# A change to a kernel

A Trainium2 kernel in raw Bass for eight cores. Each change is traced through the code before it is run; then its result is given, and at the end why.

## The inputs

From the reference program:

~~~python
kernel_name = 'mk_seq_preln_d1_jaxref_1024_888129'
def setup_inputs(seed: int = 0):
    np.random.seed(seed)
    _w = jnp.asarray
    def _L0_attn_setup():
        import jax, jax.numpy as jnp
        import numpy as np
        B, N, DIM = (2, 4096, 1024)
        H, DH, F = (16, 64, 256)
        key = jax.random.key(seed)
        ks = jax.random.split(key, 12)
        s = 1.0 / np.sqrt(DIM)
        inp = {'x': jax.random.normal(ks[0], (B, N, DIM), jnp.float32), 'Wq': jax.random.normal(ks[1], (DIM, H * DH), jnp.float32) * s, 'bq': jax.random.normal(ks[2], (H * DH,), jnp.float32) * 0.02, 'Wk': jax.random.normal(ks[3], (DIM, H * DH), jnp.float32) * s, 'bk': jax.random.normal(ks[4], (H * DH,), jnp.float32) * 0.02, 'Wv': jax.random.normal(ks[5], (DIM, H * DH), jnp.float32) * s, 'bv': jax.random.normal(ks[6], (H * DH,), jnp.float32) * 0.02, 'Wproj': jax.random.normal(ks[7], (H * DH, DIM), jnp.float32) * s, 'bproj': jax.random.normal(ks[8], (DIM,), jnp.float32) * 0.02, 'wq_feat': jax.random.normal(ks[9], (DH, F), jnp.float32) / np.sqrt(DH), 'wk_feat': jax.random.normal(ks[10], (DH, F), jnp.float32) / np.sqrt(DH)}
        return inp
    _L0_attn_in = _L0_attn_setup()
    def _L0_ffn_setup():
        import jax, jax.numpy as jnp
        import numpy as np
        D_MODEL = 1024
        D_FF = 4096
        NUM_EXPERTS = 8
        B, N = (16, 1024)
        key = jax.random.key(seed)
        ks = jax.random.split(key, 7)
        s_in = 1.0 / np.sqrt(D_MODEL)
        s_ff = 1.0 / np.sqrt(D_FF)
        return {'x': jax.random.normal(ks[0], (B, N, D_MODEL), dtype=jnp.float32), 'Wr': jax.random.uniform(ks[1], (D_MODEL, NUM_EXPERTS), jnp.float32, -s_in, s_in), 'br': jax.random.uniform(ks[2], (NUM_EXPERTS,), jnp.float32, -s_in, s_in), 'W1': jax.random.uniform(ks[3], (NUM_EXPERTS, D_MODEL, D_FF), jnp.float32, -s_in, s_in), 'b1': jax.random.uniform(ks[4], (NUM_EXPERTS, D_FF), jnp.float32, -s_in, s_in), 'W2': jax.random.uniform(ks[5], (NUM_EXPERTS, D_FF, D_MODEL), jnp.float32, -s_ff, s_ff), 'b2': jax.random.uniform(ks[6], (NUM_EXPERTS, D_MODEL), jnp.float32, -s_ff, s_ff)}
    _L0_ffn_in = _L0_ffn_setup()
    _d = {
        "L0_attn_x": _L0_attn_in["x"],
        "L0_attn_Wq": _L0_attn_in["Wq"],
        "L0_attn_bq": _L0_attn_in["bq"],
        "L0_attn_Wk": _L0_attn_in["Wk"],
        "L0_attn_bk": _L0_attn_in["bk"],
        "L0_attn_Wv": _L0_attn_in["Wv"],
        "L0_attn_bv": _L0_attn_in["bv"],
        "L0_attn_Wproj": _L0_attn_in["Wproj"],
        "L0_attn_bproj": _L0_attn_in["bproj"],
        "L0_attn_wq_feat": _L0_attn_in["wq_feat"],
        "L0_attn_wk_feat": _L0_attn_in["wk_feat"],
        "L0_ffn_Wr": _L0_ffn_in["Wr"],
        "L0_ffn_br": _L0_ffn_in["br"],
        "L0_ffn_W1": _L0_ffn_in["W1"],
        "L0_ffn_b1": _L0_ffn_in["b1"],
        "L0_ffn_W2": _L0_ffn_in["W2"],
        "L0_ffn_b2": _L0_ffn_in["b2"],
    }
    _x0 = _d["L0_attn_x"]
    _d["L0_attn_x"] = jax.random.normal(jax.random.fold_in(jax.random.key(seed), 1), (8, 8192, 1024), dtype=_x0.dtype)
    del _x0
    return _d
~~~

## The kernel

This version passes the check below. Parts that the changes do not touch are left out, as marked.

~~~python
import contextlib
import numpy as np
import ml_dtypes
import concourse.bass as bass
import concourse.mybir as mybir
from concourse.bass_utils import run_bass_kernel_spmd
F32 = mybir.dt.float32
BF16 = mybir.dt.bfloat16
I32 = mybir.dt.int32
AF = mybir.ActivationFunctionType
ALU = mybir.AluOpType
AXX = mybir.AxisListType.X
N_CORES = 8
SEQ = 8192
D = 1024
H = 16
FD = 256
DFF = 4096
NEXP = 8
TG = 512
NG = SEQ // TG
NSUB = SEQ // 128
NU = 8 * NG
TC = 256
NCT = SEQ // TC
LAG_Q = 7
LAG_N = 10
LAG_P = 18
RING = 11
NSLOT = NU + LAG_P + 8
Y_ACT = range(52, 63)
KB = 1024
SMALL0 = 16512
MAIN0 = 20352
MAIN_END = MAIN0 + 204 * KB
# ... lines 36 to 42 left out
def build_program():
    nc = bass.Bass("TRN2", target_bir_lowering=False)
    x_d = nc.dram_tensor("x", [SEQ, D], F32, kind="ExternalInput")
    wq_d = nc.dram_tensor("wq", [D, D], F32, kind="ExternalInput")
    wk_d = nc.dram_tensor("wk", [D, D], F32, kind="ExternalInput")
    wv_d = nc.dram_tensor("wv", [D, D], F32, kind="ExternalInput")
    wp_d = nc.dram_tensor("wp", [D, D], F32, kind="ExternalInput")
    bc_d = nc.dram_tensor("bcols", [128, 16], F32, kind="ExternalInput")
    bvr_d = nc.dram_tensor("bvrep", [128, D], F32, kind="ExternalInput")
    bpr_d = nc.dram_tensor("bprep", [128, D], F32, kind="ExternalInput")
    wqf_d = nc.dram_tensor("wqf", [128, FD], F32, kind="ExternalInput")
    wkf_d = nc.dram_tensor("wkf", [128, FD], F32, kind="ExternalInput")
    wr_d = nc.dram_tensor("wr", [128, 512], F32, kind="ExternalInput")
    rc_d = nc.dram_tensor("rconst", [128, 24], F32, kind="ExternalInput")
    w1_d = nc.dram_tensor("w1", [NEXP * D, DFF], F32, kind="ExternalInput")
    b1_d = nc.dram_tensor("b1", [NEXP * 128, 32], F32, kind="ExternalInput")
    w2_d = nc.dram_tensor("w2", [NEXP * DFF, D], F32, kind="ExternalInput")
    b2_d = nc.dram_tensor("b2", [NEXP, D], F32, kind="ExternalInput")
    eye_d = nc.dram_tensor("eyebf", [128, 128], BF16, kind="ExternalInput")
    eyef_d = nc.dram_tensor("eyef", [128, 128], F32, kind="ExternalInput")
    out_d = nc.dram_tensor("out", [SEQ, D], F32, kind="ExternalOutput")
    x1_scr = nc.dram_tensor("x1scr", [SEQ, D], F32, kind="Internal")
    xn_scr = nc.dram_tensor("xnscr", [NG, 128, 8, TG], BF16, kind="Internal")
    y_scr = nc.dram_tensor("yscr", [SEQ, D], BF16, kind="Internal")
    di_scr = nc.dram_tensor("discr", [2 * NG, 64, 64], F32, kind="Internal")
    ctx = contextlib.ExitStack()
    def at(name, shape, dt, off):
        return nc.alloc_sbuf_tensor_at(name, shape, dt, offset=off)
    small_at = [SMALL0]
    def small(name, shape, dt):
        n = 4 * int(np.prod(shape[1:]))
        t = at(name, shape, dt, small_at[0])
        small_at[0] += (n + 31) // 32 * 32
        assert small_at[0] <= MAIN0
        return t
    def main(name, shape, dt, kb):
        return at(name, shape, dt, MAIN0 + int(kb * KB))
    def sem(name):
        return ctx.enter_context(nc.semaphore(name))
    epscol = small("epscol", [128, 1], F32)
    eyef = small("eyef_s", [128, 128], F32)
    ones128 = small("ones128", [128, 128], F32)
    part = small("part", [128, 1], F32)
    ones32 = small("ones32", [128, 32], BF16)
    rc = small("rconst_s", [128, 24], F32)
# ... lines 88 to 100 left out
    lnv = [small(f"lnv{i}", [128, 4], F32) for i in range(2)]
    rstd = [small(f"rstd{i}", [128, 4], F32) for i in range(2)]
    bsty = small("bsty", [128, 48], F32)
    mvy = small("mvy", [128, 8], F32)
    lnvy = small("lnvy", [128, 4], F32)
    rstdy = small("rstdy", [128, 4], F32)
    nmy = small("nmy", [128, 4], F32)
    nmry = small("nmry", [128, 4], F32)
    wk = main("wk_s", [128, 8, D], BF16, 0)
    wv = main("wv_s", [128, 8, D], BF16, 16)
    wq = main("wq_s", [128, 8, D], BF16, 32)
    wp = main("wp_s", [128, 8, D], BF16, 48)
    xnT = [main(f"xnT{i}", [128, 8, TG], BF16, 64 + 8 * i) for i in range(2)]
    kT = main("kT", [128, 8, TG], BF16, 80)
    v = [main(f"v{i}", [128, 4, H, 65], BF16, 88 + 8.125 * i) for i in range(2)]
    kp = [main(f"kp{i}", [128, 2, 1024], BF16, 104.25 + 4 * i) for i in range(2)]
    ctxacc = main("ctxacc", [65, H * FD], F32, 112.25)
    xa = [main(f"xa{i}", [128, D], F32, 128.25 + 4 * i) for i in range(8)]
    xn = [main(f"xn{i}", [128, 4, D], BF16, 160.25 + 8 * i) for i in range(2)]
    bvrep = main("bvrep_s", [128, D], F32, 176.25)
    dinvb = main("dinvb", [128, 8, TG], F32, 0)
    attT = [main(f"attT{i}", [128, 8, TG], BF16, 16 + 8 * i) for i in range(2)]
    qT = main("qT", [128, 8, TG], BF16, 80)
    xb = [main(f"xb{i}", [128, D], F32, 88 + 4 * i) for i in range(8)]
    wr = main("wr_s", [128, 512], F32, 120)
    qp = [main(f"qp{i}", [128, 2048], BF16, 128.25 + 4 * i) for i in range(RING)]
    y = [main(f"y{i}", [128, D], BF16, 172.25 + 2 * i) for i in range(8)]
    b0 = 188.25
    eye = main("eye", [128, 128], BF16, b0)
    wqf = main("wqf_s", [128, FD], BF16, b0 + 0.25)
    wkf = main("wkf_s", [128, FD], BF16, b0 + 0.75)
    ctxT = main("ctxT", [128, 32, 64], BF16, b0 + 1.25)
    ks = main("ks", [128, 32, 32], BF16, b0 + 5.25)
    bprep = main("bprep_s", [128, D], F32, b0 + 7.25)
    dsb = main("dsb", [128, TG], F32, b0 + 11.25)
    dre = main("dre", [64, 64], F32, b0 + 13.25)
    drr = main("drr", [64, 64], F32, b0 + 13.5)
    w1 = main("w1_s", [128, 8, DFF], BF16, 0)
    ytc = [main(f"ytc{i}", [128, 8, TC], BF16, 64 + 4 * i) for i in range(3)]
    x1c = [main(f"x1c{i}", [128, D], F32, 76 + 4 * i) for i in range(3)]
    b2rep = main("b2rep", [128, D], F32, 88)
# ... lines 142 to 145 left out
    PF = [ctx.enter_context(nc.psum_tensor(f"pf{i}", [128, 1024], F32)) for i in range(2)]
    PK = ctx.enter_context(nc.psum_tensor("pk", [128, 512], F32))
    PV = ctx.enter_context(nc.psum_tensor("pv", [128, 512], F32))
    PC = ctx.enter_context(nc.psum_tensor("pc", [128, 512], F32))
    PT = ctx.enter_context(nc.psum_tensor("pt", [128, 512], F32))
    PTb = [b.bitcast(BF16) for b in (PT[:, :], PC[:, :], PF[1][:, 0:512], PF[1][:, 512:1024])]
    PD = PC[:, :]
    PX = [PV[:, :], PK[:, :]]
# ... lines 154 to 175 left out
    s_xst = [sem(f"s_xst{i}") for i in range(2)]
    s_kmm = sem("s_kmm")
    s_kev = sem("s_kev")
    s_vmm = sem("s_vmm")
    s_vev = sem("s_vev")
    s_kf = sem("s_kf")
    s_kexp = sem("s_kexp")
    s_ctx = sem("s_ctx")
    s_cev = sem("s_cev")
    s_ctf = sem("s_ctf")
    s_cfin = sem("s_cfin")
    s_xnl = [sem(f"s_xnl{i}") for i in range(2)]
    s_qmm = sem("s_qmm")
    s_qev = sem("s_qev")
    s_qf = sem("s_qf")
    s_qexp = sem("s_qexp")
    s_dmm = sem("s_dmm")
    s_dadd = sem("s_dadd")
    s_dre = sem("s_dre")
    s_drc = sem("s_drc")
    s_dist = sem("s_dist")
    s_dbc = [sem(f"s_dbc{i}") for i in range(2)]
    s_n = sem("s_n")
    s_att = sem("s_att")
    s_pr = sem("s_pr")
    s_xb = [sem(f"s_xb{i}") for i in range(8)]
    s_xbp = sem("s_xbp")
    s_x1 = sem("s_x1")
    s_x1st = [sem(f"s_x1st{i}") for i in range(8)]
    s_vy = sem("s_vy")
    s_rstdy = sem("s_rstdy")
    s_yd = sem("s_y_dve")
    s_ya = sem("s_y_act")
    s_nmr = sem("s_nmr")
    s_ysm = sem("s_ysm")
    s_wr = sem("s_wr")
    s_yst = [sem(f"s_yst{i}") for i in range(8)]
    s_rdve = sem("s_router_dve")
    s_rpe = sem("s_router_pe")
    s_idx = sem("s_idx")
    s_gb1 = sem("s_gb1")
    s_gb2 = sem("s_gb2")
# ... lines 218 to 226 left out
    N_CONST = 3
    def wait_y(eng, n):
        if n in Y_ACT:
            eng.wait_ge(s_ya, n - Y_ACT[0] + 1)
        elif n < Y_ACT[0]:
            eng.wait_ge(s_yd, n + 1)
        else:
            eng.wait_ge(s_yd, n + 1 - len(Y_ACT))
    def sp_prog(sp):
        def load_xa(n):
            if n >= 8:
                sp.wait_ge(s_aff, n - 7)
            sp.dma_start(out=xa[n % 8][:, :], in_=x_d[n * 128:(n + 1) * 128, :]
                         ).then_inc(s_xa[n % 8], 16)
        def load_xn(g):
            sp.wait_ge(s_xst[g % 2], 16 * (NG // 2))
            if g < 2:
                sp.wait_ge(s_vmm, 8 * (NG - 1 + g))
            else:
                sp.wait_ge(s_qmm, 8 * (g - 1))
            sp.dma_start(out=xnT[g % 2][:, :, :], in_=xn_scr[g]).then_inc(s_xnl[g % 2], 16)
        sp.dma_start(out=eye[:, :], in_=eye_d[:, :]).then_inc(s_eye, 16)
        for n in range(4):
            load_xa(n)
        sp.dma_start(out=bcols[:, :], in_=bc_d[:, :]).then_inc(s_bc, 16)
        sp.wait_ge(s_wk[1], 16)
        sp.dma_start(out=bvrep[:, :], in_=bvr_d[:, :]).then_inc(s_bv, 16)
# ... lines 254 to 258 left out
        sp.dma_start(out=bprep[:, :], in_=bpr_d[:, :]).then_inc(s_const, 16)
        sp.dma_start(out=eyef[:, :], in_=eyef_d[:, :]).then_inc(s_const, 16)
        sp.dma_start(out=rc[:, :], in_=rc_d[:, :]).then_inc(s_const, 16)
        for g in range(NG):
            if 4 <= g + 2 < NG:
                for s in range(4):
                    load_xa(4 * (g + 2) + s)
            if g < 2:
                sp.wait_ge(s_tev, 8 * (g + 1))
            else:
                for s in range(4):
                    sp.wait_ge(s_aff, 4 * g + s + 1)
                    if s == 0:
                        sp.wait_ge(s_kmm, 8 * (g - 1))
                        sp.wait_ge(s_vmm, 8 * (g - 1))
                        sp.wait_ge(s_xst[g % 2], 16 * (g // 2))
                    sp.dma_start_transpose(out=xnT[g % 2][:, :, s * 128:(s + 1) * 128],
                                           in_=xn[g % 2][:, s, :]).then_inc(s_xtr[g % 2], 16)
                sp.wait_ge(s_xtr[g % 2], 64 * (g // 2))
            sp.dma_start(out=xn_scr[g], in_=xnT[g % 2][:, :, :]).then_inc(s_xst[g % 2], 16)
        load_xn(0)
        load_xn(1)
        for u in range(NSLOT + 1):
            if u % 8 == 1 and 2 <= (u + 15) // 8 < NG:
                load_xn((u + 15) // 8)
            if u % 2 == 1 and 0 <= (u - LAG_P + 8) // 2 < NSUB:
                n = (u - LAG_P + 8) // 2
                if n < 8:
                    sp.wait_ge(s_cfin, 8)
                else:
                    wait_y(sp, n - 8)
                    sp.wait_ge(s_x1st[n % 8], 16 * (n // 8))
                sp.dma_start(out=xb[n % 8][:, :], in_=x_d[n * 128:(n + 1) * 128, :]
                             ).then_inc(s_xb[n % 8], 16)
            if u % 2 == 1 and 0 <= (u - LAG_P - 2) // 2 < NSUB:
                n = (u - LAG_P - 2) // 2
                sp.wait_ge(s_x1, 2 * n + 2)
                sp.dma_start(out=x1_scr[n * 128:(n + 1) * 128, :], in_=xb[n % 8][:, :]
                             ).then_inc(s_x1st[n % 8], 16)
            w = u - LAG_P - 6
            if w >= 0 and w % 4 < 2 and w // 4 < NSUB // 2:
                n = 2 * (w // 4) + w % 4
                wait_y(sp, n)
                sp.dma_start(out=y_scr[n * 128:(n + 1) * 128, :], in_=y[n % 8][:, :]
                             ).then_inc(s_yst[n % 8], 16)
            if u == 3:
                sp.wait_ge(s_cfin, 8)
                sp.dma_start(out=wr[:, :], in_=wr_d[:, :]).then_inc(s_wr, 16)
            if u in (NU + 9, NU + 11, NU + 13):
                if u == NU + 9:
                    sp.wait_ge(s_qmm, NU)
                    sp.wait_ge(s_qf, 2 * NU)
                load_yt(sp, (u - NU - 9) // 2)
        sp.wait_ge(s_gw1[2], 16)
        for n in range(3):
            load_x1(sp, n)
        for t in range(NCT):
# ... lines 316 to 318 left out
            for n in (2 * t, 2 * t + 1):
                sp.wait_ge(s_oc, 2 * n + 2)
                sp.dma_start(out=out_d[n * 128:(n + 1) * 128, :], in_=x1c[n % 3][:, :]
                             ).then_inc(s_ost[n % 3], 16)
                if n + 3 < NSUB:
                    sp.wait_ge(s_ost[n % 3], 16 * (n // 3 + 1))
                    load_x1(sp, n + 3)
        for i in range(3):
            sp.wait_ge(s_ost[i], 16 * len(range(i, NSUB, 3)))
    def load_yt(sp, t):
        for n in (2 * t, 2 * t + 1):
            sp.wait_ge(s_yst[n % 8], 16 * (n // 8 + 1))
        sp.dma_start_transpose(out=ytc[t % 3][:, :, :], in_=y_scr[t * TC:(t + 1) * TC, :]
                               ).then_inc(s_ytc[t % 3], 16)
    def load_x1(sp, n):
        sp.wait_ge(s_x1st[n % 8], 16 * (n // 8 + 1))
        sp.dma_start(out=x1c[n % 3][:, :], in_=x1_scr[n * 128:(n + 1) * 128, :]
                     ).then_inc(s_x1c[n % 3], 16)
    def act_prog(act):
        n_ln = [0]
        def rstd_of(s_var, n_var, var, ln, out, s_out):
            act.wait_ge(s_var, n_var)
            act.activation(ln, var, AF.Ln, bias=epscol[:, :], scale=1.0).then_inc(s_ln, 1)
            n_ln[0] += 1
            act.wait_ge(s_ln, n_ln[0])
            act.activation(out, ln, AF.Exp, bias=0.0, scale=-0.5).then_inc(s_out, 1)
        def rstd_0(s):
            rstd_of(s_va, s + 1, mv[0][:, 2 * s + 1:2 * s + 2], lnv[0][:, s:s + 1],
                    rstd[0][:, s:s + 1],
                    s_rstd)
        def rstd_a(g):
            rstd_of(s_va, 4 * (g + 1), mv[g % 2][:, 1:8:2], lnv[g % 2][:, 0:4],
                    rstd[g % 2][:, 0:4], s_rstd)
        def rstd_y(j):
            s = 2 * (j % 2)
            rstd_of(s_vy, 2 * (j + 1), mvy[:, 2 * s + 1:2 * s + 4:2], lnvy[:, s:s + 2],
                    rstdy[:, s:s + 2], s_rstdy)
        def apply_y(n):
            s = n % 4
            c = 2 * (n - Y_ACT[0])
            act.activation(nmy[:, s:s + 1], mvy[:, 2 * s:2 * s + 1], AF.Copy, bias=0.0,
                           scale=-1.0).then_inc(s_nmr, 1)
            act.wait_ge(s_rstdy, n // 2 + 1)
            act.wait_ge(s_nmr, c + 1)
            act.activation(nmry[:, s:s + 1], nmy[:, s:s + 1], AF.Identity, bias=0.0,
                           scale=rstdy[:, s:s + 1]).then_inc(s_nmr, 1)
            act.wait_ge(s_nmr, c + 2)
            act.wait_ge(s_ysm, (n - 8) // 2 + 1)
            act.wait_ge(s_yst[n % 8], 16 * (n // 8))
            act.activation(y[n % 8][:, :], xb[n % 8][:, :], AF.Identity,
                           bias=nmry[:, s:s + 1], scale=rstdy[:, s:s + 1]).then_inc(s_ya, 1)
        def d_regroup(hf):
            act.wait_ge(s_dadd, hf + 1)
            if hf >= 1:
                act.wait_ge(s_drc, hf)
            act.dma_start(out=dre[:, :],
                          in_=dsb[0:128:16, :].rearrange("h (a b) -> h a b", b=64)
                          ).then_inc(s_dre, 16)
        def d_store(hf):
            act.wait_ge(s_drc, hf + 1)
            act.dma_start(out=di_scr[hf], in_=drr[:, :]).then_inc(s_dist, 16)
        def d_spread(hf):
            h0 = 4 * (hf % 2)
            act.wait_ge(s_dist, 16 * (hf + 1))
            if hf == 0:
                act.wait_ge(s_kmm, NU)
            if hf >= 2:
                act.wait_ge(s_att, 4 * (hf - 1))
            for par in range(2):
                act.dma_start(out=dinvb[64 * par:64 * par + 64, h0:h0 + 4, :],
                              in_=di_scr[hf, 32 * par:32 * par + 32, :]
                              .rearrange("(c a) b -> c (a b)", a=8).partition_broadcast(64)
                              ).then_inc(s_dbc[hf % 2], 16)
        def t_ev(g, p):
            n, s, half = 8 * g + p, p // 2, p % 2
            act.wait_ge(s_tp, n + 1)
            act.activation(xnT[g][:, 4 * half:4 * half + 4, s * 128:(s + 1) * 128],
                           PTb[n % 4][:, 0:512].rearrange("p (c t) -> p c t", t=128),
                           AF.Copy).then_inc(s_tev, 1)
        def k_ev(g, p):
            act.wait_ge(s_kmm, 8 * g + p + 1)
            act.activation(kT[:, p, :], PK[:, :], AF.Identity, bias=bkc[:, p:p + 1], scale=1.0
                           ).then_inc(s_kev, 1)
        def k_exp(g, p):
            n = 8 * g + p
            for par in range(2):
                act.wait_ge(s_kf, 2 * n + par + 1)
                if par == 0 and n >= 2:
                    act.wait_ge(s_ctx, n - 1)
                act.activation(kp[p % 2][:, par, :], PF[par][:, :], AF.Exp).then_inc(s_kexp, 1)
        def q_ev(n):
            act.wait_ge(s_qmm, n + 1)
            act.activation(qT[:, n % 8, :], PX[(n - LAG_Q) % 2] if n >= LAG_Q else PK[:, :], AF.Identity,
                           bias=bqc[:, n % 8:n % 8 + 1], scale=1.0).then_inc(s_qev, 1)
        def q_exp(u, fc):
            act.wait_ge(s_qf, 2 * u + fc + 1)
            if fc == 0 and u >= RING:
                act.wait_ge(s_n, u - RING + 1)
            act.activation(qp[u % RING][:, fc * 1024:(fc + 1) * 1024], PF[fc][:, :], AF.Exp
                           ).then_inc(s_qexp, 1)
# ... lines 419 to 428 left out
        for p in range(8):
            t_ev(1, p)
        for g in range(NG):
            for p in range(8):
                if g == 0 and p == 1:
                    rstd_a(2)
                k_exp(g, p)
                if g + 1 < NG:
                    k_ev(g + 1, p)
                elif p >= 1:
                    if p == 1:
                        act.wait_ge(s_const, 16 * N_CONST)
                    q_ev(p - 1)
                if p == 4 and g + 3 < NG:
                    rstd_a(g + 3)
        for u in range(NSLOT + 1):
            if u + LAG_Q < NU:
                q_ev(u + LAG_Q)
            if u < NU:
                q_exp(u, 0)
                q_exp(u, 1)
            if u % 4 == 0 and 4 <= u <= NU:
                d_regroup(u // 4 - 1)
            if u % 4 == 1 and 5 <= u <= NU + 1:
                d_store((u - 5) // 4)
            if u % 4 == 2 and 6 <= u <= NU + 2:
                d_spread((u - 6) // 4)
            w = u - LAG_P - 4
            if w >= 0 and w % 4 == 0 and w < NU:
                rstd_y(w // 4)
                for n in (w // 2, w // 2 + 1):
                    if n in Y_ACT:
                        apply_y(n)
        act.wait_ge(s_gb1, 16)
        for n, (t, fc) in enumerate(F1_ORDER):
            act.wait_ge(s_f1, n + 1)
            act.activation(hb[t % 3][:, fc, :], P1[n % 4], AF.Relu, bias=b1selT[:, fc:fc + 1],
                           scale=1.0).then_inc(s_hev, 1)
    def dve_prog(dve):
        n_d = [0]
        def mark(ins):
            n_d[0] += 1
            ins.then_inc(s_d, 1)
            return n_d[0]
        def stats_a(g, s):
            n = 4 * g + s
            dve.wait_ge(s_xa[n % 8], 16 * (n // 8 + 1))
            b = 12 * s
            dve.bn_stats(bst[:, b:b + 6], xa[n % 8][:, 0:512])
            c = mark(dve.bn_stats(bst[:, b + 6:b + 12], xa[n % 8][:, 512:1024]))
            dve.wait_ge(s_d, c)
            dve.bn_aggr(mv[g % 2][:, 2 * s:2 * s + 2],
                        bst[:, b:b + 12].rearrange("p (a b) -> p a b", b=6)
                        ).then_inc(s_va, 1)
        def apply_a(g, s):
            n = 4 * g + s
            if g == 0:
                dve.wait_ge(s_rstd, s + 1)
            elif s == 0:
                dve.wait_ge(s_rstd, g + 4)
            if g in (2, 3):
                dve.wait_ge(s_tp, 8 * (g - 2) + 2 * s + 2)
            elif g >= 4 and s == 0:
                dve.wait_ge(s_xtr[g % 2], 64 * (g // 2 - 1))
            dve.tensor_scalar(xn[g % 2][:, s, :], xa[n % 8][:, :],
                              mv[g % 2][:, 2 * s:2 * s + 1], rstd[g % 2][:, s:s + 1], ALU.subtract, ALU.mult).then_inc(s_aff, 1)
        def c_acc(g, p):
            dst = ctxacc[:, p * 512:(p + 1) * 512]
            dve.wait_ge(s_ctx, 8 * g + p + 1)
            if g == 0:
                dve.tensor_copy(dst, PC[0:65, :]).then_inc(s_cev, 1)
            else:
                dve.wait_ge(s_cev, 8 * (g - 1) + p + 1)
                dve.tensor_tensor(dst, PC[0:65, :], dst, ALU.add).then_inc(s_cev, 1)
        def v_ev(g, p):
            s, half = p % 4, p // 4
            if g == 0 and p == 0:
                dve.wait_ge(s_bv, 16)
            dve.wait_ge(s_vmm, 8 * g + p + 1)
            dve.tensor_tensor(v[g % 2][:, s, half * 8:half * 8 + 8, 0:64],
                              PV[:, :].rearrange("p (a b) -> p a b", b=64),
                              bvrep[:, half * 512:half * 512 + 512]
                              .rearrange("p (a b) -> p a b", b=64), ALU.add).then_inc(s_vev, 1)
        def c_fin(p):
            pv = PT[:, 0:260].rearrange("p (a b) -> p a b", b=65)
            dve.wait_ge(s_ctf, p + 1)
            dve.tensor_copy(ctxT[:, 4 * p:4 * p + 4, :], pv[:, :, 0:64])
            dve.tensor_copy(ks[:, 4 * p:4 * p + 4, 16 * (p % 2)], pv[:, :, 64]).then_inc(s_cfin, 1)
        def att(n):
            g, p = n // 8, n % 8
            dve.wait_ge(s_n, n + 1)
            if p % 4 == 0:
                dve.wait_ge(s_dbc[p // 4], 32 * (g + 1))
                if p == 0 and g >= 2:
                    dve.wait_ge(s_pr, 8 * (g - 1))
            dve.tensor_tensor(attT[g % 2][:, p, :], PX[(n + LAG_N) % 2], dinvb[:, p, :], ALU.mult
                              ).then_inc(s_att, 1)
        def d_add(hf):
            dve.wait_ge(s_dmm, hf + 1)
            if hf >= 1:
                dve.wait_ge(s_dre, 16 * hf)
            dve.tensor_scalar(dsb[:, :], PD, 1e-6, None, ALU.add).then_inc(s_dadd, 1)
        def d_rec(hf):
            dve.wait_ge(s_dre, 16 * (hf + 1))
            if hf >= 1:
                dve.wait_ge(s_dist, 16 * hf)
            dve.reciprocal(drr[:, :], dre[:, :]).then_inc(s_drc, 1)
        def x1_ev(w):
            n, half = w // 2, w % 2
            dve.wait_ge(s_pr, w + 1)
            if half == 0:
                dve.wait_ge(s_xbp, n + 1)
            dst = xb[n % 8][:, half * 512:half * 512 + 512]
            dve.tensor_tensor(dst, PX[(w + LAG_P + 1) % 2], dst, ALU.add).then_inc(s_x1, 1)
        def stats_y(w):
            n, half = w // 2, w % 2
            s = n % 4
            b = 12 * s
            dve.wait_ge(s_x1, w + 1)
            c = mark(dve.bn_stats(bsty[:, b + 6 * half:b + 6 * half + 6],
                                  xb[n % 8][:, half * 512:half * 512 + 512]))
            if half == 1:
                dve.wait_ge(s_d, c)
                dve.bn_aggr(mvy[:, 2 * s:2 * s + 2],
                            bsty[:, b:b + 12].rearrange("p (a b) -> p a b", b=6)
                            ).then_inc(s_vy, 1)
        def apply_y(n):
            s = n % 4
            dve.wait_ge(s_rstdy, n // 2 + 1)
            if n >= 8:
                dve.wait_ge(s_ysm, (n - 8) // 2 + 1)
                dve.wait_ge(s_yst[n % 8], 16 * (n // 8))
            dve.tensor_scalar(y[n % 8][:, :], xb[n % 8][:, :], mvy[:, 2 * s:2 * s + 1],
                              rstdy[:, s:s + 1], ALU.subtract, ALU.mult).then_inc(s_yd, 1)
        dve.memset(epscol[:, :], 1e-5).then_inc(s_ms, 1)
        for i in range(2):
# ... lines 565 to 577 left out
        for p in range(8):
            v_ev(0, p)
            if p >= 4:
                stats_a(2, p - 4)
        for g in range(NG):
            for p in range(8):
                if p > 0:
                    c_acc(g, p - 1)
                elif g > 0:
                    c_acc(g - 1, 7)
                if g + 1 < NG:
                    v_ev(g + 1, p)
                if g == 0 and 1 <= p < 5:
                    apply_a(2, p - 1)
                if g + 3 < NG:
                    if p < 4:
                        stats_a(g + 3, p)
                    else:
                        apply_a(g + 3, p - 4)
                if g == NG - 1 and p >= 2:
                    if p == 2:
                        dve.wait_ge(s_ms, 5)
                    c_fin(p - 2)
        for u in range(NSLOT + 1):
            if u == 0:
                c_acc(NG - 1, 7)
                c_fin(6)
            if u == 1:
                c_fin(7)
            if u % 4 == 1 and 5 <= u <= NU + 1:
                d_add((u - 5) // 4)
            if u % 4 == 2 and 6 <= u <= NU + 2:
                d_rec((u - 6) // 4)
            if 0 <= u - LAG_N < NU:
                att(u - LAG_N)
            if 0 <= u - LAG_P < NU:
                x1_ev(u - LAG_P)
                stats_y(u - LAG_P)
            w = u - LAG_P - 5
            if w >= 0 and w % 4 < 2 and w // 4 < NSUB // 2:
                n = 2 * (w // 4) + w % 4
                if n not in Y_ACT:
                    apply_y(n)
        dve.wait_ge(s_wr, 16)
        dve.wait_ge(s_ysm, NSUB // 2)
        c = mark(dve.scalar_tensor_tensor(dsb[:, :], PT[:, :], 1.0, wr[:, :], ALU.mult,
                                          ALU.mult, accum_out=part[:, :]))
        dve.wait_ge(s_d, c)
        dve.tensor_scalar(rsum[:, :], rc[:, 16:24], part[:, :], None, ALU.mult
                          ).then_inc(s_rdve, 1)
        dve.wait_ge(s_rpe, 1)
        c = mark(dve.scalar_tensor_tensor(score[:, :], PK[:, 0:8], 1.0 / SEQ, rc[:, 0:8],
                                          ALU.mult, ALU.add))
        dve.wait_ge(s_d, c)
        c = mark(dve.reduce_max(smax[:, :], score[:, :], axis=AXX))
        dve.wait_ge(s_d, c)
        c = mark(dve.tensor_scalar(cand[:, :], score[:, :], smax[:, :], -8.0, ALU.is_ge,
                                   ALU.mult))
        dve.wait_ge(s_d, c)
        c = mark(dve.tensor_tensor(cand2[:, :], cand[:, :], rc[:, 8:16], ALU.add))
        dve.wait_ge(s_d, c)
        dve.tensor_reduce(esel[:, :], cand2[:, :], AXX, ALU.min).then_inc(s_rdve, 1)
        dve.wait_ge(s_gb2, 16)
        for n in range(NSUB):
            xt = x1c[n % 3]
            dve.wait_ge(s_x1c[n % 3], 16 * (n // 3 + 1))
# ... lines 644 to 649 left out
    def pe_prog(pe):
        def t_a(g, p):
            n, s, half = 8 * g + p, p // 2, p % 2
            if half == 0:
                pe.wait_ge(s_aff, 4 * g + s + 1)
            if n >= 4:
                pe.wait_ge(s_tev, n - 3)
            for c in range(4):
                c0 = (4 * half + c) * 128
                i_t = pe.transpose(PTb[n % 4][:, c * 128:(c + 1) * 128],
                                   xn[g % 2][:, s, c0:c0 + 128], eye[:, :])
            i_t.then_inc(s_tp, 1)
        def k_proj(g, p):
            if p == 0 and g < 2:
                pe.wait_ge(s_tev, 8 * (g + 1))
            elif p == 0:
                pe.wait_ge(s_xtr[g % 2], 64 * (g // 2))
            if 8 * g + p >= 1:
                pe.wait_ge(s_kev, 8 * g + p)
            if g == 0 and p % 4 == 0:
                pe.wait_ge(s_wk[p // 4], 16)
            for dc in range(8):
                i_k = pe.matmul(PK[:, :], wk[:, dc, p * 128:(p + 1) * 128],
                                xnT[g % 2][:, dc, :], start=(dc == 0), stop=(dc == 7))
            i_k.then_inc(s_kmm, 1)
        def v_proj(g, p):
            s, half = p % 4, p // 4
            if g == 0 and s == 0:
                pe.wait_ge(s_wv[half], 16)
            if 8 * g + p >= 1:
                pe.wait_ge(s_vev, 8 * g + p)
            for dc in range(8):
                i_v = pe.matmul(PV[:, :], xnT[g % 2][:, dc, s * 128:(s + 1) * 128],
                                wv[:, dc, half * 512:half * 512 + 512],
                                start=(dc == 0), stop=(dc == 7))
            i_v.then_inc(s_vmm, 1)
        def k_feat(g, p):
            n = 8 * g + p
            pe.wait_ge(s_kev, n + 1)
            if n >= 1:
                pe.wait_ge(s_kexp, 2 * n)
            for s in range(4):
                for par in range(2):
                    i_f = pe.matmul(PF[par][:, s * 256:(s + 1) * 256],
                                    kT[64 * par:64 * par + 64, p, s * 128:(s + 1) * 128],
                                    wkf[64 * par:64 * par + 64, :], start=True, stop=True)
                    if s == 3:
                        i_f.then_inc(s_kf, 1)
        def k_ctx(g, p):
# ... lines 699 to 702 left out
            if n >= 1:
                pe.wait_ge(s_cev, n)
            for par in range(2):
                for s in range(4):
                    i_c = pe.matmul(PC[0:65, par * 256:(par + 1) * 256],
                                    v[g % 2][:, s, 2 * p + par, :],
                                    kp[p % 2][:, par, s * 256:(s + 1) * 256],
                                    start=(s == 0), stop=(s == 3))
            i_c.then_inc(s_ctx, 1)
        def ctx_t(p):
            pe.wait_ge(s_cev, 8 * (NG - 1) + p + 1)
            if p >= 1:
                pe.wait_ge(s_cfin, p)
            for i in range(4):
                c0 = p * 512 + i * 128
                i_t = pe.transpose(PT[:, i * 65:(i + 1) * 65], ctxacc[:, c0:c0 + 128],
                                   eyef[0:65, 0:65])
            i_t.then_inc(s_ctf, 1)
        def q_proj(n):
# ... lines 722 to 724 left out
            if n == 0:
                pe.wait_ge(s_wq, 16)
                pe.wait_ge(s_kev, NU)
            elif u < 0:
                pe.wait_ge(s_qev, n)
            elif u == 0:
                pe.wait_ge(s_vev, NU)
            elif u < LAG_N:
                pe.wait_ge(s_qev, n - 1)
            else:
                pe.wait_ge(s_att, u - LAG_N + 1)
            for dc in range(8):
                i_q = pe.matmul(PX[u % 2] if u >= 0 else PK[:, :],
                                wq[:, dc, p * 128:(p + 1) * 128],
                                xnT[g % 2][:, dc, :], start=(dc == 0), stop=(dc == 7))
            i_q.then_inc(s_qmm, 1)
        def q_feat(u):
            pe.wait_ge(s_qev, u + 1)
            for fc in range(2):
                if u >= 1:
                    pe.wait_ge(s_qexp, 2 * u - 1 + fc)
                elif fc == 0:
                    pe.wait_ge(s_kexp, 2 * NU)
                for par in range(2):
                    i_f = pe.matmul(PF[fc][:, par * 512:(par + 1) * 512],
                                    wqf[64 * par:64 * par + 64, fc * 128:(fc + 1) * 128],
                                    qT[64 * par:64 * par + 64, u % 8, :], start=True, stop=True)
                i_f.then_inc(s_qf, 1)
        def num(n):
            p, u = n % 8, n + LAG_N
            if n == 0:
                pe.wait_ge(s_cfin, 8)
            if u > LAG_P:
                pe.wait_ge(s_x1, u - LAG_P)
            else:
                pe.wait_ge(s_qev, u + LAG_Q - 1)
            pe.wait_ge(s_qexp, 2 * n + 2)
            for fc in range(2):
                for par in range(2):
                    c0 = fc * 1024 + par * 512
                    i_n = pe.matmul(PX[u % 2][64 * par:64 * par + 64, :],
                                    ctxT[:, 4 * p + 2 * par + fc, :],
                                    qp[n % RING][:, c0:c0 + 512], start=(fc == 0),
                                    stop=(fc == 1))
            i_n.then_inc(s_n, 1)
        def den(hf):
            if hf == 0:
                pe.wait_ge(s_cfin, 8)
            else:
                pe.wait_ge(s_dadd, hf)
            pe.wait_ge(s_qexp, 8 * (hf + 1))
            for k in range(2):
                for fc in range(2):
                    for j in range(4):
                        pair, par = 4 * hf + 2 * (j % 2) + k, j // 2
                        c0 = fc * 1024 + par * 512
                        i_d = pe.matmul(PD[32 * j:32 * j + 32, :],
                                        ks[:, 4 * (pair % 8) + 2 * par + fc, :],
                                        qp[pair % RING][:, c0:c0 + 512],
                                        start=(k == 0 and fc == 0),
                                        stop=(k == 1 and fc == 1))
            i_d.then_inc(s_dmm, 1)
        def proj(w):
            g, s, half, u = w // 8, (w % 8) // 2, w % 2, w + LAG_P
            if w % 8 == 0:
                pe.wait_ge(s_att, 8 * (g + 1))
            if w == 0:
                pe.wait_ge(s_wp, 16)
            if u - 1 + LAG_Q < NU:
                pe.wait_ge(s_qev, u + LAG_Q)
            elif u - 1 - LAG_N < NU:
                pe.wait_ge(s_att, u - LAG_N)
            else:
                pe.wait_ge(s_x1, w - 1)
            for dc in range(8):
                i_p = pe.matmul(PX[(u + 1) % 2], attT[g % 2][:, dc, s * 128:(s + 1) * 128],
                                wp[:, dc, half * 512:half * 512 + 512],
                                start=(dc == 0), stop=(dc == 7))
            i_p.then_inc(s_pr, 1)
        def y_sum(j):
            wait_y(pe, 2 * j)
            wait_y(pe, 2 * j + 1)
            if j == 0:
                pe.wait_ge(s_ms, 6)
            for half in range(2):
                for k in range(2):
                    r0 = 32 * (half + 2 * k)
                    i_s = pe.matmul(PT[r0:r0 + 32, :], ones32[:, :],
                                    y[(2 * j + k) % 8][:, half * 512:half * 512 + 512],
                                    start=(j == 0), stop=(j == NSUB // 2 - 1))
            i_s.then_inc(s_ysm, 1)
        pe.wait_ge(s_eye, 16)
# ... lines 817 to 825 left out
        pe.wait_ge(s_ms, 3)
        for g in range(NG):
            for p in range(8):
                k_feat(g, p)
                if g + 1 < NG:
                    k_proj(g + 1, p)
                elif p >= 1:
# ... lines 833 to 835 left out
                elif g > 0:
                    k_ctx(g - 1, 7)
                if g + 1 < NG:
                    v_proj(g + 1, p)
                if g == NG - 1 and p >= 2:
                    if p == 2:
                        pe.wait_ge(s_const, 16 * N_CONST)
                    ctx_t(p - 2)
        pe.wait_ge(s_wqf, 16)
        for u in range(NSLOT):
            if 0 <= u - LAG_N < NU:
                num(u - LAG_N)
            if 0 <= u - LAG_P < NU:
                proj(u - LAG_P)
            if u + LAG_Q < NU:
                q_proj(u + LAG_Q)
            if u == 0:
                k_ctx(NG - 1, 7)
                ctx_t(6)
            if u == 1:
                ctx_t(7)
            if u < NU:
                q_feat(u)
            if u % 4 == 0 and 4 <= u <= NU:
                den(u // 4 - 1)
            w = u - LAG_P - 7
            if w >= 0 and w % 4 == 0 and w // 4 < NSUB // 2:
                y_sum(w // 4)
        pe.wait_ge(s_rdve, 1)
        pe.matmul(PK[:, 0:8], ones128[:, :], rsum[:, :], start=True, stop=True
                  ).then_inc(s_rpe, 1)
        def f1(t, fc):
            n = F1_POS[(t, fc)]
            if n >= 4:
                pe.wait_ge(s_hev, n - 3)
            for dc in range(8):
                i_f = pe.matmul(P1[n % 4], w1[:, dc, fc * 128:(fc + 1) * 128],
                                ytc[t % 3][:, dc, :], start=(dc == 0), stop=(dc == 7))
            i_f.then_inc(s_f1, 1)
        def f2(t, k, fc0, fc1):
            st, half = k // 2, k % 2
            for fc in range(fc0, fc1):
                i_f = pe.matmul(P2[k], hb[t % 3][:, fc, st * 128:(st + 1) * 128],
                                w2[fc][:, half * 512:half * 512 + 512],
                                start=(fc == 0), stop=(fc == 31))
            if fc1 == 32:
                i_f.then_inc(s_f2, 1)
# ... lines 883 to 889 left out
        for t in range(NCT):
            pe.wait_ge(s_hev, F1_DONE[t])
            if t == 0:
                for q, (f0, f1e) in enumerate(W2_BLOCKS):
                    pe.wait_ge(s_gw2[q], 16)
                    for k in range(4):
                        f2(0, k, f0, f1e)
            else:
                for k in range(4):
                    pe.wait_ge(s_oc, 4 * (t - 1) + k + 1)
# ... lines 900 to 903 left out
                    f1(t + 3, fc)
    def pool_prog(pool):
        pool.wait_ge(s_xa[1], 16)
        for i in range(2):
            pool.dma_start(out=wk[:, :, i * 512:(i + 1) * 512],
                           in_=wk_d.rearrange("(dc p) c -> p dc c", p=128)
                           [:, :, i * 512:(i + 1) * 512]).then_inc(s_wk[i], 16)
        pool.dma_start(out=wkf[:, :], in_=wkf_d[:, :]).then_inc(s_wkf, 16)
        for i in range(2):
            pool.dma_start(out=wv[:, :, i * 512:(i + 1) * 512],
                           in_=wv_d.rearrange("(dc p) c -> p dc c", p=128)
                           [:, :, i * 512:(i + 1) * 512]).then_inc(s_wv[i], 16)
        pool.dma_start(out=wqf[:, :], in_=wqf_d[:, :]).then_inc(s_wqf, 16)
        pool.wait_ge(s_kmm, 32)
        pool.dma_start(out=wq[:, :, :], in_=wq_d.rearrange("(dc p) c -> p dc c", p=128)
                       ).then_inc(s_wq, 16)
        pool.wait_ge(s_kmm, 48)
        pool.dma_start(out=wp[:, :, :], in_=wp_d.rearrange("(dc p) c -> p dc c", p=128)
                       ).then_inc(s_wp, 16)
        pool.wait_ge(s_const, 16 * N_CONST)
        for n in range(NSUB):
            pool.wait_ge(s_xb[n % 8], 16 * (n // 8 + 1))
            pool.tensor_tensor(xb[n % 8][:, :], xb[n % 8][:, :], bprep[:, :], ALU.add
                               ).then_inc(s_xbp, 1)
        pool.wait_ge(s_rdve, 2)
        pool.tensor_copy(eseli[:, :], esel[:, :]).then_inc(s_idx, 1)
        pool.wait_ge(s_idx, 1)
        e = pool.value_load(eseli[0:1, 0:1])
        pool.dma_start(out=b1selT[:, :],
                       in_=b1_d.rearrange("(e p) f -> p e f", p=128)[:, bass.ds(e, 1), :]
                       ).then_inc(s_gb1, 16)
        w1_src = w1_d.rearrange("(k p) f -> p k f", p=128)
        w2_src = w2_d.rearrange("(k p) c -> p k c", p=128)
        for b, (c0, cw) in enumerate(W1_BLOCKS):
            pool.dma_start(out=w1[:, :, c0:c0 + cw],
                           in_=w1_src[:, bass.ds(e * 8, 8), c0:c0 + cw]
                           ).then_inc(s_gw1[b], 16)
        for i in range(8):
            pool.wait_ge(s_x1st[i], 16 * (NSUB // 8))
        pool.dma_start(out=b2rep[:, :],
                       in_=b2_d[bass.ds(e, 1), :].partition_broadcast(128)
                       ).then_inc(s_gb2, 16)
        for i in range(8):
            pool.wait_ge(s_yst[i], 16 * (NSUB // 8))
        for q, (f0, f1e) in enumerate(W2_BLOCKS):
            dst = w2a[:, f0:f1e, :] if f1e <= 18 else w2b[:, f0 - 18:f1e - 18, :]
            pool.dma_start(out=dst, in_=w2_src[:, bass.ds(e * 32 + f0, f1e - f0), :]
                           ).then_inc(s_gw2[q], 16)
    with nc.Block() as block:
# ... lines 953 to 959 left out
_NC_CACHE = {}
def _get_nc():
    if "nc" not in _NC_CACHE:
        _NC_CACHE["nc"] = build_program()
    return _NC_CACHE["nc"]
# ... lines 965 to 969 left out
    def c(a):
        return np.ascontiguousarray(np.asarray(a, dtype=f32))
    def rows(a):
        return np.ascontiguousarray(np.broadcast_to(c(a).reshape(1, -1), (128, a.size)))
# ... lines 974 to 1007 left out
def kernel(**inputs):
    nc = _get_nc()
    in_maps = _stage_inputs(**inputs)
    res = run_bass_kernel_spmd(nc, in_maps, core_ids=list(range(N_CORES)))
    out = np.stack([np.asarray(r["out"], dtype=np.float32) for r in res.results], axis=0)
    return out
~~~

## The check

Each version is built for the chip and then run in the instruction-level simulator with its race detector on. The run must end, and the outputs must be finite and agree with the reference within bounds. A version can fail by a data race, a semaphore race, a deadlock, NaN or inf, wrong values, a read of memory that it has not written, or a refusal by the build. The simulator fills memory that was never written with NaN and refuses most reads of bytes that still belong to an earlier tile.

## Change 1, to the kernel above

~~~diff
--- before.py
+++ after.py
@@ -64,7 +64,6 @@
     x1_scr = nc.dram_tensor("x1scr", [SEQ, D], F32, kind="Internal")
     xn_scr = nc.dram_tensor("xnscr", [NG, 128, 8, TG], BF16, kind="Internal")
     y_scr = nc.dram_tensor("yscr", [SEQ, D], BF16, kind="Internal")
-    di_scr = nc.dram_tensor("discr", [2 * NG, 64, 64], F32, kind="Internal")
     ctx = contextlib.ExitStack()
     def at(name, shape, dt, off):
         return nc.alloc_sbuf_tensor_at(name, shape, dt, offset=off)
@@ -118,7 +117,8 @@
     xa = [main(f"xa{i}", [128, D], F32, 128.25 + 4 * i) for i in range(8)]
     xn = [main(f"xn{i}", [128, 4, D], BF16, 160.25 + 8 * i) for i in range(2)]
     bvrep = main("bvrep_s", [128, D], F32, 176.25)
-    dinvb = main("dinvb", [128, 8, TG], F32, 0)
+    dinvb = [main(f"dinvb{i}", [128, TG], F32, 2 * i) for i in range(4)]
+    drow = main("drow", [128, 4 * TG], F32, 8)
     attT = [main(f"attT{i}", [128, 8, TG], BF16, 16 + 8 * i) for i in range(2)]
     qT = main("qT", [128, 8, TG], BF16, 80)
     xb = [main(f"xb{i}", [128, D], F32, 88 + 4 * i) for i in range(8)]
@@ -193,8 +193,8 @@
     s_dadd = sem("s_dadd")
     s_dre = sem("s_dre")
     s_drc = sem("s_drc")
-    s_dist = sem("s_dist")
-    s_dbc = [sem(f"s_dbc{i}") for i in range(2)]
+    s_drow = sem("s_drow")
+    s_shf = sem("s_shf")
     s_n = sem("s_n")
     s_att = sem("s_att")
     s_pr = sem("s_pr")
@@ -285,12 +285,13 @@
                 n = (u - LAG_P + 8) // 2
                 if n < 8:
                     sp.wait_ge(s_cfin, 8)
+                    sp.wait_ge(s_qf, 2 * (u - 2))
                 else:
                     wait_y(sp, n - 8)
                     sp.wait_ge(s_x1st[n % 8], 16 * (n // 8))
                 sp.dma_start(out=xb[n % 8][:, :], in_=x_d[n * 128:(n + 1) * 128, :]
                              ).then_inc(s_xb[n % 8], 16)
-            if u % 2 == 1 and 0 <= (u - LAG_P - 2) // 2 < NSUB:
+            if u % 2 == 0 and 0 <= (u - LAG_P - 2) // 2 < NSUB:
                 n = (u - LAG_P - 2) // 2
                 sp.wait_ge(s_x1, 2 * n + 2)
                 sp.dma_start(out=x1_scr[n * 128:(n + 1) * 128, :], in_=xb[n % 8][:, :]
@@ -374,21 +375,15 @@
             act.dma_start(out=dre[:, :],
                           in_=dsb[0:128:16, :].rearrange("h (a b) -> h a b", b=64)
                           ).then_inc(s_dre, 16)
-        def d_store(hf):
+        def d_back(hf):
             act.wait_ge(s_drc, hf + 1)
-            act.dma_start(out=di_scr[hf], in_=drr[:, :]).then_inc(s_dist, 16)
-        def d_spread(hf):
-            h0 = 4 * (hf % 2)
-            act.wait_ge(s_dist, 16 * (hf + 1))
             if hf == 0:
                 act.wait_ge(s_kmm, NU)
-            if hf >= 2:
-                act.wait_ge(s_att, 4 * (hf - 1))
-            for par in range(2):
-                act.dma_start(out=dinvb[64 * par:64 * par + 64, h0:h0 + 4, :],
-                              in_=di_scr[hf, 32 * par:32 * par + 32, :]
-                              .rearrange("(c a) b -> c (a b)", a=8).partition_broadcast(64)
-                              ).then_inc(s_dbc[hf % 2], 16)
+            else:
+                act.wait_ge(s_shf, 4 * hf)
+            for r0 in (0, 32):
+                act.dma_start(out=drow[r0:128:64, :].rearrange("p (a b) -> p a b", b=64),
+                              in_=drr[:, :]).then_inc(s_drow, 16)
         def t_ev(g, p):
             n, s, half = 8 * g + p, p // 2, p % 2
             act.wait_ge(s_tp, n + 1)
@@ -449,10 +444,8 @@
                 q_exp(u, 1)
             if u % 4 == 0 and 4 <= u <= NU:
                 d_regroup(u // 4 - 1)
-            if u % 4 == 1 and 5 <= u <= NU + 1:
-                d_store((u - 5) // 4)
             if u % 4 == 2 and 6 <= u <= NU + 2:
-                d_spread((u - 6) // 4)
+                d_back((u - 6) // 4)
             w = u - LAG_P - 4
             if w >= 0 and w % 4 == 0 and w < NU:
                 rstd_y(w // 4)
@@ -517,12 +510,17 @@
         def att(n):
             g, p = n // 8, n % 8
             dve.wait_ge(s_n, n + 1)
-            if p % 4 == 0:
-                dve.wait_ge(s_dbc[p // 4], 32 * (g + 1))
-                if p == 0 and g >= 2:
-                    dve.wait_ge(s_pr, 8 * (g - 1))
-            dve.tensor_tensor(attT[g % 2][:, p, :], PX[(n + LAG_N) % 2], dinvb[:, p, :], ALU.mult
+            dve.wait_ge(s_shf, n + 1)
+            if p == 0 and g >= 2:
+                dve.wait_ge(s_pr, 8 * (g - 1))
+            dve.tensor_tensor(attT[g % 2][:, p, :], PX[(n + LAG_N) % 2], dinvb[n % 4][:, :], ALU.mult
                               ).then_inc(s_att, 1)
+        def spread(n):
+            dve.wait_ge(s_drow, 32 * (n // 4 + 1))
+            if n >= 4:
+                dve.wait_ge(s_att, n - 3)
+            dve.stream_shuffle(dinvb[n % 4][:, :], drow[:, (n % 4) * TG:(n % 4 + 1) * TG],
+                               [0] * 32).then_inc(s_shf, 1)
         def d_add(hf):
             dve.wait_ge(s_dmm, hf + 1)
             if hf >= 1:
@@ -531,7 +529,7 @@
         def d_rec(hf):
             dve.wait_ge(s_dre, 16 * (hf + 1))
             if hf >= 1:
-                dve.wait_ge(s_dist, 16 * hf)
+                dve.wait_ge(s_drow, 32 * hf)
             dve.reciprocal(drr[:, :], dre[:, :]).then_inc(s_drc, 1)
         def x1_ev(w):
             n, half = w // 2, w % 2
@@ -606,18 +604,20 @@
                 c_fin(7)
             if u % 4 == 1 and 5 <= u <= NU + 1:
                 d_add((u - 5) // 4)
-            if u % 4 == 2 and 6 <= u <= NU + 2:
-                d_rec((u - 6) // 4)
             if 0 <= u - LAG_N < NU:
                 att(u - LAG_N)
             if 0 <= u - LAG_P < NU:
                 x1_ev(u - LAG_P)
                 stats_y(u - LAG_P)
+            if 0 <= u - LAG_N + 1 < NU:
+                spread(u - LAG_N + 1)
             w = u - LAG_P - 5
             if w >= 0 and w % 4 < 2 and w // 4 < NSUB // 2:
                 n = 2 * (w // 4) + w % 4
                 if n not in Y_ACT:
                     apply_y(n)
+            if u % 4 == 2 and 6 <= u <= NU + 2:
+                d_rec((u - 6) // 4)
         dve.wait_ge(s_wr, 16)
         dve.wait_ge(s_ysm, NSUB // 2)
         c = mark(dve.scalar_tensor_tensor(dsb[:, :], PT[:, :], 1.0, wr[:, :], ALU.mult,
~~~

### Trace

1. Hunks in order.
- `di_scr` is removed.
- `dinvb` becomes four [128,512] F32 tiles at MAIN0+0..8 KB. A new `drow` [128,2048] F32 sits at 8..16 KB. Both lie over `wk` (0..16 KB).
- `s_dist` and `s_dbc` give way to `s_drow` and `s_shf`.
- SP: early `xb` loads also wait on `s_qf`, and `x1_scr` stores move from odd to even u.
- ACT: `d_store` and `d_spread` become `d_back`, at u % 4 == 2, before `rstd_y`.
- DVE: `att` waits on `s_shf`. A new `spread(n)` runs at u = n+9, after `stats_y` and before `apply_y`. `d_rec` waits on `s_drow` and moves to the end of the trip.

2. Is the data layout of the new route right? `dre` row 8h+a holds head row h, piece a, since `in_=dsb[0:128:16, :].rearrange("h (a b) -> h a b", b=64)`. `den` puts row block j at 32j, with par = j // 2; its 32 rows carry two pairs, so h = 2j + (p % 2), and k adds in the other pair's terms. The old spread took rows 32·par + 8c + a to pair c. The new one writes `drow[r0:128:64, :]`, two partitions of 32×64, from the 64 rows of `drr`: partition r0+64·par, column 512c+64a+b receives row 32·par+8c+a. This is the same mapping. Both sides count 4096 elements, and the partition step is in dim 0, as the Trainium skill's SBUF page requires. With r0 = 0 and 32, partitions 0, 32, 64 and 96 are filled, and a mask of 32 zeros copies lane 0 of each 32-partition group. Partitions 0..63 get par 0 and 64..127 get par 1. The layout holds.

3. Does the shuffle read unwritten bytes? `drow[:, (n % 4) * TG:...]` names 128 partitions, of which four are written as `drow`. The others hold `wk` chunks 4..7, which the `wk` DMAs wrote in full. Those bytes are bf16 weights of moderate size, so as fp32 words they are finite, and mask 0 discards them. Nothing here is never-written memory. Input and output both start at partition 0 in SBUF and are fp32. The skill lists `STREAM_SHUFFLE` as a VectorE op; it does not state the builder's checks on this call.

4. Is the overlay on `wk` safe? `d_back(0)` waits `s_kmm >= NU`, so every k projection has completed before `drow` is written. `spread(0)` waits `s_drow >= 32`, which follows from that, before it writes `dinvb[0]`. This closes.

5. Can the two DMAs that share `s_drow` confuse a wait? Each hf adds 32 and every wait asks for a multiple of 32. The next pair is issued only after `s_shf >= 4*hf`, and those shuffles had waited for the full 32·hf. No partial count of a later pair can meet an earlier wait.

6. Reuse of `drr`, `dinvb` and `drow`. `d_rec(hf)` waits `s_drow >= 32*hf`, so both DMAs of hf-1 have read `drr`. `spread(n)` for n >= 4 waits `s_att >= n-3`, so `att(n-4)` has read its tile. `att(n)` waits `s_shf >= n+1`, a semaphore between two DVE instructions that carry a true dependency. `d_back(hf)` waits for four shuffles of hf-1 before overwriting `drow`. The data orders hold.

7. SP edits. The load of `xb[0]` is at u = 11 and waits `s_qf >= 18`, which q_feat(8) gives. `xb[7]` is at u = 25 and waits 46, from q_feat(22). The store of n = 0 moves to u = 20 and waits `s_x1 >= 2`, from `x1_ev(1)` at DVE u = 19. None of these demands something behind it so far.

8. First trips of the new ACT wait. ACT u = 6 runs `d_back(0)`, which needs `s_drc` 1 from `d_rec(0)` at DVE u = 6. ACT u = 10 runs `d_back(1)`, which needs `s_shf >= 4`, that is `spread(3)` at DVE u = 12. ACT thus stands two trips behind DVE. Can DVE get to u = 12 without ACT?
- `att(2)` needs `num(2)` at PE u = 12, which waits `s_qev >= 18` and `s_qexp >= 6`. q_ev(17) comes at the start of ACT u = 10, so 18 is reached.
- PE u = 11: `q_feat(11)` needs `s_qexp` 21 and 22, from q_exp(10), before `d_back(1)` in ACT u = 10.
- `d_rec(1)` at DVE u = 10 needs `s_dre` 32, from `d_regroup(1)` at ACT u = 8.

So `spread(3)` runs and ACT goes on. This trip closes, with ACT two trips late.

9. A middle trip, where `rstd_y` and `apply_y` are also live. ACT u = 22: 22 % 4 == 2, so `d_back(4)` runs, waiting `s_shf >= 16`. Only after it comes `w = u - LAG_P - 4` = 0 and `rstd_y(0)`.
- `s_shf` 16 is the increment of `spread(15)`, at DVE u = 24.
- DVE u = 23: `spread(14)` brings `s_shf` to 15. Then `w = u - LAG_P - 5` = 0, n = 0, 0 is not in `Y_ACT` (52..62), and `apply_y(0)` runs `dve.wait_ge(s_rstdy, n // 2 + 1)`, that is `s_rstdy >= 1`.
- `s_rstdy` is incremented only in `rstd_y`, whose first call is `rstd_y(0)` on ACT, behind `d_back(4)`.

ACT waits for `spread(15)`; `spread(15)` is behind `apply_y(0)` on DVE; `apply_y(0)` waits for an ACT instruction behind `d_back(4)`. Is there any other source for either count? `s_shf` has one increment per `spread`, and `s_rstdy` one per `rstd_y`. A wait on an engine's stream holds the instructions after it. The cycle is closed.

10. Is u = 22 the first such trip? At ACT u = 18, `d_back(3)` needs `s_shf` 12, from `spread(11)` at DVE u = 20. DVE at 19 and 20 has w = -4 and -3, so no `apply_y` stands in the way. It needs `num` at PE u = 19 and 20, which wait `s_x1` 1 and 2 from DVE u = 18 and 19, and `proj` at PE u = 20, which waits `s_qev >= 27`. q_ev(26) belongs to ACT u = 19, which is behind `d_back(3)`. But `num(10)` precedes `proj(2)` in PE u = 20. DVE u = 20, however, runs `x1_ev(2)`, waiting `s_pr >= 3` from `proj(2)`, before `spread(11)`.

11. So step 10 exposes the cycle earlier: `proj(w)` takes the first branch (u-1+7 = 26 < 128) and waits `s_qev >= u + LAG_Q` = 27. q_ev(n) makes the count n+1, so 27 is q_ev(26), issued at ACT u = 19. ACT is held at u = 18 by `s_shf >= 12`, which needs `spread(11)`, behind `x1_ev(2)`. This is a closed cycle at hf = 3, before that of step 9. The partly omitted code of `act_prog` cannot supply it, as the q_ev calls of the main loop are printed.

12. Weighing. Layout, overlays, buffer reuse and semaphore counts close. The wait `act.wait_ge(s_shf, 4 * hf)`, two DVE trips ahead of its place on ACT, makes ACT, DVE and PE wait on each other from hf = 3. The hf = 4 loop through `rstd_y` would stop the run by itself. Neither depends on timing. The forecast is a deadlock.

Verdict before the run: it deadlocks (chance of passing: 3 in 100).

### Result

The version read memory that it had not written, or went out of bounds.

~~~text
RuntimeError: Attempt to read data for sbuf tensor drow_99 (id: 62) accessed memory that's potentially conflicting with
  - wk_s_72 (line 69, 
~~~

## Trying a fix

The message, cut after "line 69,", says that a read of `drow_99` met bytes still held by `wk_s_72`. `drow` covers 8..16 KB, inside `wk` at 0..16 KB. `d_back` writes only partitions 0, 64, 32 and 96 through `drow[r0:128:64, :]`. The added `dve.stream_shuffle` names all 128, so `spread(0)` reads 124 partitions still owned by `wk`. Step 3 wrongly took old finite weights as readable. A repair must write all of `drow` after the last read of `wk` and before `d_back(0)`; one memset with its own semaphore does so and keeps the route. Step 11 found a deadlock behind it: `d_back(hf)` at ACT trip 4hf+6 needs `spread(4*hf-1)` at DVE trip 4hf+8. Its call must follow `d_regroup(hf+1)` at ACT trip 4hf+8.

~~~diff
--- before.py
+++ after.py
@@ -196,4 +196,5 @@
     s_drow = sem("s_drow")
     s_shf = sem("s_shf")
+    s_dz = sem("s_dz")
     s_n = sem("s_n")
     s_att = sem("s_att")
@@ -380,4 +381,5 @@
             if hf == 0:
                 act.wait_ge(s_kmm, NU)
+                act.wait_ge(s_dz, 1)
             else:
                 act.wait_ge(s_shf, 4 * hf)
@@ -445,6 +447,6 @@
             if u % 4 == 0 and 4 <= u <= NU:
                 d_regroup(u // 4 - 1)
-            if u % 4 == 2 and 6 <= u <= NU + 2:
-                d_back((u - 6) // 4)
+            if u % 4 == 0 and 8 <= u <= NU + 4:
+                d_back((u - 8) // 4)
             w = u - LAG_P - 4
             if w >= 0 and w % 4 == 0 and w < NU:
@@ -603,4 +605,6 @@
             if u == 1:
                 c_fin(7)
+                dve.wait_ge(s_kmm, NU)
+                dve.memset(drow[:, :], 0.0).then_inc(s_dz, 1)
             if u % 4 == 1 and 5 <= u <= NU + 1:
                 d_add((u - 5) // 4)
~~~

The memset claims every byte of `drow` after the last k projection, and `s_dz` orders it before the first DMA. At ACT trip 4hf+8, `d_regroup(hf+1)` needs only the start of DVE trip 4hf+9, which lies past `spread(4*hf-1)` and before `spread(4*hf)`; PE then needs only ACT work already issued. The last `d_back(31)` falls at trip 132, inside the loop. The risk left is a stricter race report or a value fault in the shuffle route. Chance of passing: 84 in 100.

The patched version passed the check.

The run confirms that the patched version passes; it was not run on a chip. For the refused read, the memset only quiets the check: of the bytes that `spread` reads, those that it leaves zero lie in lanes that the mask discards. The moved `d_back` is a separate repair, of the deadlock that step 11 traced. No run tested the moved `d_back` alone. "Its call must follow `d_regroup(hf+1)`" is too strong: `spread(4*hf-1)` does not need that regroup, so the same trip before it would also do. That a repair "must" write all of `drow` before `d_back(0)` is too strong as well: DMAs that filled all 128 partitions of `drow` themselves would also leave no byte of `wk` in the read.

## Why change 1 failed

The deciding rule is the stated check: most reads of bytes that still belong to an earlier tile are refused, this one among them, and the mask `[0] * 32` does not exempt lanes that it discards. Before the change, the two `partition_broadcast(64)` DMAs filled both halves of `dinvb`, so `att` read only bytes written under that name.

With that mask each group of 32 takes its own lane 0, which the DMA has written, so this read alone should not harm a chip (not run).

On a chip. Only the checker objects to this; by the code and the pages no harm to the result on a chip follows (not run).

The trace in hindsight. Step 3 went wrong. It counted correctly that four partitions are written as `drow`, then closed with "Nothing here is never-written memory." That tests for never-written memory only; the check also refuses most reads of an earlier tile's bytes, and step 3's own facts meet that rule. Step 4 has the order of the accesses right, but the order does not settle whether the overlay is safe under the check, so its "This closes." goes too far.

Step 12 therefore wrongly listed the overlays among what closes, and forecast the later fault. `spread(0)` at DVE u = 9 comes well before ACT is held at u = 18.

The deadlock of steps 10 and 11 recounts correctly, though no run shows it. In the patched version `d_back(3)` stands at ACT u = 20, behind `q_ev(26)` at u = 19, so `proj(2)` can go on and `spread(11)` follows. Step 9's hf = 4 loop would never have been reached, since ACT stops at hf = 3; the move to u = 24 puts `d_back(4)` behind `rstd_y(0)` and removes it too.

To carry over. When a new tile overlies an older one and is filled on only some partitions, compare the full partition range of each read with the rows written under the new name. This check counts lanes that a shuffle mask discards as read.
